# A change to a kernel

A Trainium2 kernel in raw Bass. Each change is traced through the code before it is run; then its result is given, and at the end why.

## The inputs

The reference program's inputs, by name, type and shape:

~~~text
x: float32 [32, 64, 512]
ctx_768: float32 [32, 512, 384]
mask_BxS2_bf1: bool [32, 512]
L0_xattn_Wq: float32 [512, 512]
L0_xattn_Wk: float32 [384, 512]
L0_xattn_Wv: float32 [384, 512]
L0_xattn_Wo: float32 [512, 512]
L0_attn_wq: float32 [512, 512]
L0_attn_wk: float32 [512, 512]
L0_attn_wv: float32 [512, 512]
L0_attn_wo: float32 [512, 512]
L0_ffn_w_router: float32 [512]
L0_ffn_W1: float32 [512, 2048]
L0_ffn_b1: float32 [2048]
L0_ffn_W2: float32 [2048, 512]
L0_ffn_b2: float32 [512]
~~~

## The kernel

This version passes the check below. Parts that the changes do not touch are left out, as marked.

~~~python
from contextlib import ExitStack
import numpy as np
import concourse.bass as bass
from concourse import mybir
F32 = mybir.dt.float32
F32R = mybir.dt.float32r
U8 = mybir.dt.uint8
U32 = mybir.dt.uint32
ALU = mybir.AluOpType
ACT = mybir.ActivationFunctionType
AX_X = mybir.AxisListType.X
P = 128
# ... lines 13 to 25 left out
def perceiver_layer(nc, x, ctxT, mask, wq, wk, wv, wo, aq, ak, av, ao, router, w1, b1, w2, b2,
                    cos_tab, sin_tab, causal, same_in, before_in, fold_in, slot_in, row_in, out):
    B, SQ, D = x.shape
    _, C, SK = ctxT.shape
    HD = D // HEADS
    DT, CT, KT = D // P, C // P, SK // P
    G = B * SQ // P
    BPG = P // SQ
    CH = 4
# ... lines 35 to 41 left out
    with stack:
# ... lines 43 to 47 left out
        psum = stack.enter_context(nc.psum_tensor("psum", [P, 8, 512], F32))
        bank = [psum[:, i, :] for i in range(8)]
# ... lines 50 to 425 left out
        def layer_norm(act, t):
            act.wait_ge(s3_cu, 1 if isinstance(t, int) and t < G - 2 else 2)
            act.activation(xn3[:], tok[:, bass.ds(t, 1), :].rearrange("p a n -> p (a n)"), ACT.Identity,
                           bias=sh3[:, bass.ds(t, 1)], scale=rs3[:, bass.ds(t, 1)]).then_inc(s3_xn, 1)
# ... lines 430 to 633 left out
        def act_start(act):
# ... lines 635 to 645 left out
            def high(c, k):
# ... lines 647 to 664 left out
            for k in range(DT):
                high(0, k)
            weight(2)
            weight(3)
            for c in range(NCH):
                if c + 1 < NCH:
                    deviation(c + 2, CH * (c + 2), slice(0, CH))
                    normalize(c + 2, CH * (c + 1), CH * (c + 2))
                    high(c + 1, 0)
                    high(c + 1, 1)
# ... lines 675 to 680 left out
                if c + 1 < NCH:
                    high(c + 1, 2)
                    high(c + 1, 3)
# ... lines 684 to 810 left out
        def act_cross(act):
# ... lines 812 to 814 left out
            def second_tokens():
                act.wait_ge(s3_XT, 1)
                layer_norm(act, 1)
            def third_tokens():
                act_x(act, 2, 2, bank[5])
                layer_norm(act, 3)
            def tile(g, first, last):
                for q in range(GPT - 1 if last else GPT):
# ... lines 823 to 831 left out
                    if last and q == 1:
                        act.wait_ge(s_cx, 2 * B)
                        layer_norm(act, 0)
            tiles(act, tile)
            act_x(act, 1, 1, bank[2])
            layer_norm(act, 2)
# ... lines 838 to 885 left out
        same, before, fold = m("same", [P, P], F32), m("before", [P, SQ], F32), m("fold", [P, SQ], F32)
# ... lines 887 to 892 left out
        s4_c, s4_on = sem("p4_const"), sem("p4_ones")
# ... lines 894 to 930 left out
        s3_XT, s3_xh, s3_xl = sem("p3_XT"), sem("p3_xh"), sem("p3_xl")
# ... lines 932 to 934 left out
        s3_S, s3_ms, s3_mx, s3_su, s3_ex = sem("p3_S"), sem("p3_ms"), sem("p3_mx"), sem("p3_su"), sem("p3_ex")
        s3_sm, s3_rc, s3_pn = sem("p3_sum"), sem("p3_rc"), sem("p3_pn")
        s3_PT, s3_pa = sem("p3_PT"), sem("p3_pa")
        s3_zero, s3_sq, s3_pX = sem("p3_zero"), sem("p3_squares"), sem("p3_pX")
        s3_PV, s3_oa, s3_od, s3_Wo, s3_x = sem("p3_PV"), sem("p3_oa"), sem("p3_od"), sem("p3_Wo"), sem("p3_x")
        def has(t):
            return not isinstance(t, int) or 0 <= t < G
# ... lines 942 to 960 left out
        def project_values(pe, b, ph):
            pair, e = ph // 2 % 2, ph % 2
            return project(pe, b, x3_h[pair][:, e], x3_l[pair][:, e], vw_h, vw_l)
        def pe_x(pe, t, place):
# ... lines 965 to 967 left out
            ins.then_inc(s3_XT, 1)
# ... lines 969 to 974 left out
        TURNED = G - 3
        def scores_by_batch(pe, ph):
            pair, e = ph // 2 % 2, ph % 2
# ... lines 978 to 985 left out
        def scores(pe, ph):
            pair, e = ph // 2 % 2, ph % 2
            for n in range(DT):
                for b in range(BPG):
                    q, c = slice(b * SQ, (b + 1) * SQ), (n // 2 * BPG + b) * SQ
                    for r in range(4):
                        ins = pe.matmul(bank[4 + r][n % 2 * SQ:(n % 2 + 1) * SQ, c:c + SQ],
                                        q_T[pair][head_rows(r), n, e, q], k_T[pair][head_rows(r), n, e, q],
                                        start=True, stop=True, tile_position=(r * HD, n % 2 * SQ))
            return ins
        def probabilities(pe, buf, h):
            for r in range(4):
                ins = pe.transpose(bank[h][:, r * P:(r + 1) * P],
                                   sm[:, buf, r, h, :, :].rearrange("p b k -> p (b k)"), ident[:])
            return ins
        def values(pe, buf, first_bank=0):
            for n in range(DT):
                for r in range(4):
                    for b in range(BPG):
                        rows, h = slice(b * SQ, (b + 1) * SQ), n * P + r * HD
                        ins = pe.matmul(bank[first_bank + b][head_rows(r), n * SQ:(n + 1) * SQ], v_s[rows, buf, h:h + HD],
                                        pT[rows, n // 2, r, n % 2, :], start=True, stop=True,
                                        tile_position=(b * SQ, r * HD))
            return ins
        def exchanged_values(pe, t, buf):
            pe.wait_ge(s3_pX, 64 * t + 64)
            settle(pe)
            for n in range(DT):
                for r in range(4):
                    for b in range(BPG):
                        rows, h = slice(b * SQ, (b + 1) * SQ), n * P + r * HD
                        ins = pe.matmul(bank[b][head_rows(r), n * SQ:(n + 1) * SQ], v_s[rows, buf, h:h + HD],
                                        pX[rows, :, r * DT + n, :], start=True, stop=True,
                                        tile_position=(b * SQ, r * HD))
            ins.then_inc(s3_PV, 1)
        def units(t):
            return has(t + 2)
        def pe_before_last(pe, t, ph):
            nxt = 1 - ph % 2
            pe.wait_ge(s3_aq, G)
            pe.wait_ge(s3_ak, G)
            pe.wait_ge(s3_ms, t)
            scores(pe, ph).then_inc(s3_S, 1)
# ... lines 1029 to 1045 stand in the diff
            par, nxt, pair = ph % 2, 1 - ph % 2, 1 - ph // 2
            w_h, w_l = (kw_h, kw_l) if par else (qw_h, qw_l)
            if isinstance(t, int) and t == G - 2:
                pe_before_last(pe, t, ph)
                return
            scores_sooner = isinstance(t, int) and t < 2
            if units(t):
                tokens = t + 3 if par else t + 4
                pe.wait_ge(s3_xl, min(tokens, G) if isinstance(t, int) else tokens)
                pe.wait_ge(s3_rq, 2 * t + 4)
                at_least(pe, s3_x, t - 2)
                if isinstance(t, int) and t == 2:
                    pe.wait_ge(s3_v, t + 1)
                project_pair(pe, bank[2], pair, w_h, w_l, (0, 1)).then_inc(s3_Q, 1)
            if scores_sooner:
                pe.wait_ge(s3_aq, 2)
                pe.wait_ge(s3_ak, 2)
                at_least(pe, s3_ms, t)
                if t == 0:
                    pe.wait_ge(s_x1, G + 1)
                scores_by_batch(pe, ph).then_inc(s3_S, 1)
            if units(t):
                pe.wait_ge(s3_xl, min(t + 4, G) if isinstance(t, int) else t + 4)
                pe.wait_ge(s3_rk, 2 * t + 4)
                pe.wait_ge(s3_v, t + 1)
                project_pair(pe, bank[3], pair, w_h, w_l, (2,))
            if has(t + 4):
                at_least(pe, s3_od, t - 1)
                pe_x(pe, t + 4, bank[0])
            if units(t):
                project_pair(pe, bank[3], pair, w_h, w_l, (3,)).then_inc(s3_K, 1)
            if not scores_sooner:
                pe.wait_ge(s3_aq, t + 2)
                pe.wait_ge(s3_ak, t + 2)
                at_least(pe, s3_ms, t)
                if isinstance(t, int) and t >= TURNED:
# ... lines 1082 to 1087 stand in the diff
                    pe.wait_ge(s3_wd, 1)
                pe.wait_ge(s3_od, t - 1)
                output_projection(pe, par).then_inc(s3_Wo, 1)
            if isinstance(t, int) and t == 1:
                pe.wait_ge(s3_rq, 2 * t + 6)
            elif not (isinstance(t, int) and t == 0):
                pe.wait_ge(s3_rk, min(2 * t + 6, 2 * G) if isinstance(t, int) else 2 * t + 6)
            if isinstance(t, int) and t == 0:
                pe.wait_ge(s3_v, 1)
            project_values(pe, bank[values_bank(t + 1)], ph + 1).then_inc(s3_V, 1)
            if has(t - 1):
                pe.wait_ge(s3_v, t + 1 if isinstance(t, int) and t == 1 else t)
# ... lines 1100 to 1105 stand in the diff
        def o_block(buf, first_bank=0):
            src = psum[:, first_bank:first_bank + BPG, 0:DT * SQ].rearrange("p b (n q) -> p b n q", n=DT)
            return src, o_h[:, buf].rearrange("p n b q -> p b n q"), o_l[:, buf].rearrange("p n b q -> p b n q")
        def p_place(h):
            return pT[:, h].rearrange("p r c q -> p (r c q)")
        def x_part(x, ph):
            return x[ph // 2 % 2][:, ph % 2].rearrange("p n c -> p (n c)")
        def act_x(act, t, ph, place):
            act.wait_ge(s3_XT, t + 1)
            at_least(act, s3_V, t - 3)
            act.activation(x_part(x3_h, ph), place, ACT.Copy).then_inc(s3_xh, 1)
        def act_exponential(act, t, par):
            act.wait_ge(s3_su, t + 1)
            s_ = sm[:, par].rearrange("p a b c d -> p (a b c d)")
            act.activation(s_, s_, ACT.Exp).then_inc(s3_ex, 1)
        def act3(act, t, ph):
            par = ph % 2
            copy = lambda o, i: act.activation(o, i, ACT.Copy)
            if has(t):
                act.wait_ge(s3_V, t + 1)
                at_least(act, s3_PV, t - 1)
                copy(v_s[:, par, :], bank[values_bank(t)]).then_inc(s3_v, 1)
            if has(t - 2):
                at_least(act, s3_Wo, t - 3)
                act.wait_ge(s3_PV, t - 1)
                src, high, _ = o_block(par)
# ... lines 1132 to 1147 stand in the diff
                copy(ow_h[:], ow_r[:]).then_inc(s3_wa, 1)
# ... lines 1149 to 1173 stand in the diff
        SWAP = [i ^ 1 for i in range(32)]
        by_position = lambda x: x.rearrange("p (u q) -> p u q", q=SQ)
        UNIT = 2 * 2 * BPG
        def rotate(dve, place, h, rotated):
            dve.tensor_tensor(by_position(r_cos[h][:]), by_position(place),
                              rope[:, 0:1, :].broadcast_to([P, UNIT, SQ]), ALU.mult).then_inc(rotated, 1)
            dve.stream_shuffle(r_sin[h][:], place, SWAP).then_inc(rotated, 1)
        def rotate_low(dve, t):
            dve.wait_ge(s3_Q, t + 3)
            at_least(dve, s3_aq, t + 2)
            rotate(dve, bank[2], 0, s3_rq)
        def rotate_high(dve, t):
            dve.wait_ge(s3_K, t + 3)
            at_least(dve, s3_ak, t + 2)
            rotate(dve, bank[3], 1, s3_rk)
        def pool_rotate(pool, t, ph, h, rotated, done):
            x = (k_T if ph % 2 else q_T)[1 - ph // 2]
            pool.wait_ge(rotated, 2 * t + 6)
            settle(pool)
            pool.tensor_tensor(by_position(r_sin[h][:]), by_position(r_sin[h][:]),
                               rope[:, 1:2, :].broadcast_to([P, UNIT, SQ]), ALU.mult).then_inc(s3_am, 1)
            pool.wait_ge(s3_am, 2 * t + 5 + h)
            at_least(pool, s3_S, t)
            settle(pool)
            pool.tensor_tensor(x[:, 2 * h:2 * h + 2].rearrange("p m t n -> p (m t n)"), r_cos[h][:], r_sin[h][:],
                               ALU.add).then_inc(done, 1)
        def next_stats(dve, t):
            dve.wait_ge(s3_x, t + 1)
            settle(dve)
            dve.bn_stats(st1[:], one_tile(t)).then_inc(s4_st, 1)
            dve.wait_ge(s4_st, t + 1)
            settle(dve)
            dve.bn_aggr(mv1[:, 0, :], st1[:]).then_inc(s4_ag, 1)
            dve.wait_ge(s4_ag, t + 1)
            dve.tensor_copy(mv3[:, bass.ds(t, 1), :], mv1[:]).then_inc(s4_mv, 1)
        def last_stats(dve, t):
            dve.wait_ge(s3_x, t + 1)
            dve.wait_ge(s4_mv, t)
            dve.bn_stats(st1[:], tok[:, t, :]).then_inc(s4_st, 1)
            dve.wait_ge(s4_st, t + 1)
            dve.bn_aggr(mv3[:, t, :], st1[:]).then_inc(s4_mv, 1)
        def act_deviations(act, tiles):
            act.wait_ge(s4_mv, tiles.stop)
            act.activation(rs3[:, tiles], mv3[:, tiles, 1], ACT.Sqrt, bias=epsb[:]).then_inc(s4_sd, 1)
        def dve_deviations(dve, tiles, done):
            dve.wait_ge(s4_sd, done + 1)
            dve.reciprocal(rs3[:, tiles], rs3[:, tiles]).then_inc(s4_rs, 1)
            dve.wait_ge(s4_rs, done + 1)
            dve.scalar_tensor_tensor(out=nmr[:, tiles], in0=mv3[:, tiles, 0], scalar=-1.0, in1=rs3[:, tiles],
                                     op0=ALU.mult, op1=ALU.mult).then_inc(s4_nm, 1)
        FIRST, MIDDLE, REST = slice(0, 2 * CH), slice(2 * CH, 3 * CH), slice(3 * CH, G)
        def dve_x(dve, t, ph, place):
            dve.wait_ge(s3_xh, t + 1)
            dve.tensor_tensor(x_part(x3_l, ph), place, x_part(x3_h, ph).bitcast(F32), ALU.subtract).then_inc(s3_xl, 1)
        def dve_mask(dve, par):
            return dve.scalar_tensor_tensor(out=sm[:, par].rearrange("p r l b k -> p r (l b k)"),
                                            in0=psum[:, 4:8, 0:4 * SQ], scalar=SCALE,
                                            in1=cmask[:].rearrange("p (a u) k -> p a (u k)", a=1)
                                            .broadcast_to([P, 4, 4 * SQ]), op0=ALU.mult, op1=ALU.add)
        def dve_o(dve, tile, buf, first_bank=0):
            src, high, low = o_block(buf, first_bank)
            dve.wait_ge(s3_oa, tile + 1)
            dve.tensor_tensor(low, src, high.bitcast(F32), ALU.subtract).then_inc(s3_od, 1)
        def dve_sum(dve, t, par):
            dve.wait_ge(s3_ex, t + 1)
            dve.tensor_reduce(rc3[:, 0, :], sm[:, par].rearrange("p n l b k -> p (n l b) k"), AX_X,
                              ALU.add).then_inc(s3_sm, 1)
            dve.wait_ge(s3_sm, t + 1)
            at_least(dve, s3_pn, t)
            dve.reciprocal(rc3[:, 1, :], rc3[:, 0, :]).then_inc(s3_rc, 1)
        def dve_max3(dve, t, par):
            dve.wait_ge(s3_ms, t + 1)
            at_least(dve, s3_su, t)
            dve.tensor_reduce(mx3[:], sm[:, par].rearrange("p n l b k -> p (n l b) k"), AX_X, ALU.max).then_inc(s3_mx, 1)
        def dve_masked(dve, t, par):
            dve.wait_ge(s3_S, t + 1)
            if isinstance(t, int) and t - 2 >= TURNED:
                dve.wait_ge(s3_PT, 2 * (t - 2 - TURNED) + 2)
            else:
                at_least(dve, s3_sq, 2 * t - 2)
            dve_mask(dve, par).then_inc(s3_ms, 1)
        def dve_squares(dve, t, par):
            by_block = sm[:, par].rearrange("p r l b (j k) -> p (r l b) j k", j=2)
            dve.wait_ge(s3_pn, t + 1)
            settle(dve)
            at_least(dve, s3_PV, t)
            for j, place in ((0, squares[:]), (1, pX[:, 1])):
                dve.transpose(place, by_block[:, :, j, :]).then_inc(s3_sq, 1)
# ... lines 1262 to 1272 stand in the diff
            par = ph % 2
            if isinstance(t, int) and t == G - 2:
                dve_before_last(dve, t, par)
                return
            scores_sooner = isinstance(t, int) and t < 2
            if has(t - 2):
                dve_o(dve, t - 2, par)
            if scores_sooner and has(t - 1):
                dve_squares(dve, t - 1, 1 - par)
            if units(t):
                rotate_low(dve, t)
            if scores_sooner:
                dve_masked(dve, t, par)
                dve_max3(dve, t, par)
            elif has(t - 1):
                dve_squares(dve, t - 1, 1 - par)
            if has(t + 4):
                dve_x(dve, t + 4, ph, bank[0])
            if units(t):
                rotate_high(dve, t)
            if not scores_sooner:
                dve_masked(dve, t, par)
# ... lines 1295 to 1316 stand in the diff
        def pool_subtract(pool, t, par):
            s_ = sm[:, par].rearrange("p n l b k -> p (n l b) k")
            pool.wait_ge(s3_mx, t + 1)
            settle(pool)
            pool.tensor_tensor(s_, s_, mx3[:].rearrange("p (u a) -> p u a", a=1).broadcast_to([P, HEADS, SQ]),
                               ALU.subtract).then_inc(s3_su, 1)
        def pool3(pool, t, ph):
            par = ph % 2
            sooner = isinstance(t, int) and t < 2
            if units(t):
                pool_rotate(pool, t, ph, 0, s3_rq, s3_aq)
            if sooner:
                pool_subtract(pool, t, par)
            if units(t):
# ... lines 1331 to 1339 stand in the diff
            pool.tensor_tensor(s_, s_, rc3[:, 1, :].rearrange("p (u a) -> p u a", a=1)
                               .broadcast_to([P, HEADS, SQ]), ALU.mult).then_inc(s3_pn, 1)
        def steps(eng, step, end):
            for t in range(end):
                step(eng, t, t % 4)
        KB = 1024
        SLOT_OF = (3, 0, 1, 2)
        XN = len(SLOT_OF)
        m = Map(nc, wo_at)
        made = m("made", [P, 4, D], F32)
        hid = m("hid", [P, 2, 4 * P], F32)
        hid_h = m("hid_h", [P, 2, 4 * P], F32R)
        assert m.at <= kk_at
        m = Map(nc, kk_at)
        xn4 = m("xn4", [P, XN, CH, D], F32)
        xn4_rows = xn4[:].rearrange("p c t n -> p (c t) n")
        xs_l = m("xs_l", [P, DT, ST * P], F32R)
        DEEP = 4
        w_h, w_l = m("w_h", [P, DEEP, 2, D], F32R), m("w_l", [P, DEEP, 2, D], F32R)
        hid_l = m("hid_l", [P, 2, 4 * P], F32R)
        dg_even = m("dg0", [P, CH, SQ], F32)
        assert m.at <= ctx_at, (m.at, ctx_at)
        dots = [Map(nc, after_xw)("dots0", [P, D], F32), Map(nc, ctx_end + 4 * 4 * D)("dots1", [P, D], F32)]
        m = Map(nc, base)
        kept = m("kept", [P, 4, D], F32)
        xs_h = m("xs_h", [P, DT, ST * P], F32R)
        assert m.at <= wo_at
        m = Map(nc, ctx_at)
        dg = [dg_even, m("dg1", [P, CH, SQ], F32)]
        junk = m("junk", [P, 2 * CH, SQ], F32)
        oh = m("oh", [P, 2, CH, P], F32)
        r1, r2 = m("r1", [P, G], F32), m("r2", [P, G], F32)
        last_raw = m("w_r3", [P, 2, D], F32)
        assert m.at <= ctx_at + 24 * KB
        m = Map(nc, masks_end)
        w_r = [m("w_r0", [P, 2, D], F32)]
        m = Map(nc, kw_h_at)
        w_r += [m("w_r1", [P, 2, D], F32), m("w_r2", [P, 2, D], F32), last_raw]
        assert m.at <= kw_h_at + 4 * DT * D
        s4_xn = sem("p4_xn")
        s4_s, s4_dg, s4_R, s4_eq = sem("p4_s"), sem("p4_dg"), sem("p4_R"), sem("p4_eq")
# ... lines 1381 to 1394 left out
        def store_passed(sp, t):
            q, i = t // TPC, t % TPC // 2
            if t % 2 == 0 and q:
                sp.wait_ge(s5_passed[i], 32 * q)
            sp.wait_ge(s4_tk, t + 1)
            sp.dma_start(outt[:, t, :], tok[:, t, :]).then_inc(s5_passed[i], 16)
        def fetch_kept(pool, q, i):
            j = 4 * q + i
            pool.wait_ge(s4_oc, j // 2 + 1)
            pool.wait_ge(s5_passed[i], 32 * (q + 1))
            if q and i == 0:
                pool.wait_ge(s5_made, 4 * q)
                for n in range(4):
                    pool.wait_ge(s5_out[n], 16 * q)
            pool.indirect_dma_start(kept[:, i, :], None, out_rows[0:(q + 1) * TPC * P, :],
                                    bass.IndirectOffsetOnAxis(ap=rows_of[:, j:j + 1], axis=0)).then_inc(s5_kept[i], 16)
        def place_made(pool, q, i):
            j = 4 * q + i
            pool.wait_ge(s5_made, j + 1)
            pool.indirect_dma_start(out_rows, bass.IndirectOffsetOnAxis(ap=rows_of[:, j:j + 1], axis=0),
                                    made[:, i, :], None).then_inc(s5_out[i], 16)
        def load(sp, f, n, e):
            at_least(sp, s5_wl, n - DEEP + 1)
            settle(sp)
            sp.dma_start(w_r[e][:, 0, :], w1[bass.ds(f, 1), :, :].rearrange("a p n -> p (a n)")).then_inc(s5_w[e], 16)
            sp.dma_start(w_r[e][:, 1, :], w2[bass.ds(f, 1), :, :].rearrange("a p n -> p (a n)")).then_inc(s5_w[e], 16)
        def split_high(act, n, e):
            act.wait_ge(s5_w[e], 32 * (n // DEEP + 1) if isinstance(n, int) else (n - e) * (32 // DEEP) + 32)
            at_least(act, s5_Y, n - DEEP + 1)
            act.activation(w_h[:, e], w_r[e][:], ACT.Copy).then_inc(s5_wh, 1)
        def split_low(pool, n, e):
            pool.wait_ge(s5_wh, n + 1)
            settle(pool)
            pool.tensor_tensor(w_l[:, e], w_r[e][:], w_h[:, e].bitcast(F32), ALU.subtract).then_inc(s5_wl, 1)
        def ffn_tiles(eng, step, after):
            for q in range(SC):
                for f in range(DEEP):
                    step(f, q * FF + f, f, q)
                with eng.Fori(1, FF // DEEP - 1) as h:
                    for e in range(DEEP):
                        step(DEEP * h + e, q * FF + DEEP * h + e, e, q)
# ... lines 1436 to 1442 stand in the diff
            dve.wait_ge(s4_xn, n + 1)
            at_least(dve, s4_s, n - 1)
            dve.tensor_tensor_reduce(dots[n % 2][:], xn4[:, SLOT_OF[n // CH], n % CH, :], router_sb[:], 1.0, 0.0,
                                     ALU.mult, ALU.add, s_all[:, n:n + 1]).then_inc(s4_s, 1)
        def dve_diagonal(dve, c):
            dve.wait_ge(s4_s, CH * c + CH)
            if c >= 2:
                dve.wait_ge(s4_R, c - 1)
            dve.tensor_tensor(dg[c % 2][:], fold[:].rearrange("p (a n) -> p a n", a=1).broadcast_to([P, CH, SQ]),
                              s_all[:, c * CH:(c + 1) * CH].rearrange("p (t a) -> p t a", a=1)
                              .broadcast_to([P, CH, SQ]), ALU.mult).then_inc(s4_dg, 1)
        def dve_scores(dve, c):
            for t in range(CH):
                dve_dot(dve, CH * c + t)
            dve_diagonal(dve, c)
        def dve_rank(dve, c):
            for h in range(2):
                dve_compare(dve, c, (2 * h, 2 * h + 1))
                dve_one_hot(dve, c, (2 * h, 2 * h + 1))
        def dve_compare(dve, c, tiles):
            dve.wait_ge(s4_R, c + 1)
            for t in tiles:
                row, own = bank4(c, 0)[:, t * SQ:(t + 1) * SQ], s_all[:, c * CH + t:c * CH + t + 1]
                dve.scalar_tensor_tensor(out=junk[:, 2 * t, :], in0=row, scalar=own, in1=ones[:],
                                         op0=ALU.is_gt, op1=ALU.mult, accum_out=r1[:, CH * c + t:CH * c + t + 1]).then_inc(s4_eq, 1)
                dve.scalar_tensor_tensor(out=junk[:, 2 * t + 1, :], in0=row, scalar=own, in1=before[:],
                                         op0=ALU.is_equal, op1=ALU.mult, accum_out=r2[:, CH * c + t:CH * c + t + 1]).then_inc(s4_eq, 1)
        def dve_one_hot(dve, c, tiles):
            dve.wait_ge(s4_eq, 2 * (CH * c + tiles[-1] + 1))
            if c >= 2:
                dve.wait_ge(s4_T, c - 1)
            for t in tiles:
                n = CH * c + t
                dve.tensor_scalar(oh[:, c % 2, t, :], slot_no[:, t % 2, :], r1[:, n:n + 1], r2[:, n:n + 1],
                                  ALU.subtract, ALU.is_equal).then_inc(s4_oh, 1)
        def dve_low(dve, c, h):
            dve.wait_ge(s4_gh, 2 * c + h + 1)
            at = slice((2 * c + h) * P, (2 * c + h + 1) * P)
            dve.tensor_tensor(xs_l[:, :, at], bank4(c, 1 + h).rearrange("p (k n) -> p k n", k=DT),
                              xs_h[:, :, at].bitcast(F32), ALU.subtract).then_inc(s4_gl, 1)
        def act_normalize(act, c, tiles=range(CH)):
            for t in tiles:
                n = CH * c + t
                act.activation(xn4[:, SLOT_OF[c], t, :], tok[:, n, :], ACT.Identity, bias=nmr[:, n:n + 1],
                               scale=rs3[:, n:n + 1]).then_inc(s4_xn, 1)
        def act_high(act, c, h):
            act.wait_ge(s4_G, 2 * c + h + 1)
            at = slice((2 * c + h) * P, (2 * c + h + 1) * P)
            act.activation(xs_h[:, :, at], bank4(c, 1 + h).rearrange("p (k n) -> p k n", k=DT),
                           ACT.Copy).then_inc(s4_gh, 1)
# ... lines 1493 to 1497 left out
        def pe_spread(pe, c):
            pe.wait_ge(s4_dg, c + 1)
            if c >= 2:
                pe.wait_ge(s4_oc, 2)
                pe.wait_ge(s4_gl, 2 * c)
            pe.matmul(bank4(c, 0)[:, 0:CH * SQ], same[:], dg[c % 2][:].rearrange("p a n -> p (a n)"),
                      start=True, stop=True).then_inc(s4_R, 1)
# ... lines 1505 to 1527 left out
        LAST = G - 1
        PAR = LAST % 2
        first_hidden = bank[4]
        def hidden_part(pe, place, e, cols):
            there = slice(cols.start % (4 * P), cols.start % (4 * P) + cols.stop - cols.start)
            for k in range(DT):
                for i, (w, y) in enumerate(((w_h, xs_h), (w_l, xs_h), (w_h, xs_l))):
                    ins = pe.matmul(place[:, there], w[:, e, 0, k * P:(k + 1) * P], y[:, k, cols],
                                    start=(k == 0 and i == 0), stop=(k == DT - 1 and i == PRODUCTS - 1))
            return ins
        def pe_end(pe):
            pe.wait_ge(s3_x, LAST - 2)
            pe_gather(pe, 0, 0)
            pe.wait_ge(s3_ms, G)
            pe_gather(pe, 0, 1)
            pe.wait_ge(s3_pn, LAST)
            pe.wait_ge(s3_od, LAST - 1)
            for h in range(2):
                probabilities(pe, 1 - PAR, h).then_inc(s3_PT, 1)
            pe.wait_ge(s3_v, G)
            output_projection(pe, PAR).then_inc(s3_Wo, 1)
            pe.wait_ge(s3_pa, 2 * (LAST - TURNED))
            values(pe, 1 - PAR).then_inc(s3_PV, 1)
            pe_spread(pe, 1)
            pe_slots(pe, 0)
            pe.wait_ge(s3_od, LAST)
            output_projection(pe, 1 - PAR, bank[6]).then_inc(s3_Wo, 1)
            pe.wait_ge(s3_pn, G)
            for h in range(2):
                probabilities(pe, PAR, h).then_inc(s3_PT, 1)
            pe.wait_ge(s3_x, LAST - 1)
            pe_gather(pe, 1, 0)
            pe.wait_ge(s4_gl, 2)
            pe.wait_ge(s5_wl, 1)
            hidden_part(pe, first_hidden, 0, slice(0, 2 * P))
            pe.wait_ge(s3_pa, 2 * (G - TURNED))
            values(pe, PAR).then_inc(s3_PV, 1)
            pe_gather(pe, 1, 1)
            pe.wait_ge(s4_oc, 1)
            pe_slots(pe, 1)
            pe.wait_ge(s3_x, LAST)
            pe.wait_ge(s3_od, G)
            output_projection(pe, PAR, bank[6]).then_inc(s3_Wo, 1)
        def act_end(act):
            copy = lambda o, i: act.activation(o, i, ACT.Copy)
# ... lines 1573 to 1586 stand in the diff
            act_deviations(act, MIDDLE)
            split_high(act, 1, 1)
            act.activation(warm, epsb[:], ACT.Gelu_apprx_tanh)
            for h in range(2):
                act.wait_ge(s3_PT, 2 * (LAST - TURNED) + 1 + h)
                copy(p_place(h), bank[h]).then_inc(s3_pa, 1)
            act_high(act, 1, 0)
            act.wait_ge(s3_Wo, LAST - 1)
            act.wait_ge(s3_PV, G)
            src, high, _ = o_block(PAR)
            copy(high, src).then_inc(s3_oa, 1)
            act_high(act, 1, 1)
            split_high(act, 2, 2)
            act.wait_ge(s4_nm, 2)
            act_normalize(act, 2)
        def dve_end(dve):
# ... lines 1603 to 1622 stand in the diff
            dve_low(dve, 1, 0)
# ... lines 1624 to 1629 stand in the diff
            add(LAST, bank[6])
            last_stats(dve, LAST)
        with nc.Block() as block:
            @block.sync
            def _(sp):
                sp_start(sp)
                sp_cross(sp)
                sp.dma_start(router_sb[:], router.rearrange("(a n) -> a n", a=1).broadcast_to([P, D]))\
                    .then_inc(s4_c, 16)
                sp.dma_start(same[:], same_in).then_inc(s4_c, 16)
                sp.dma_start(before[:], before_in).then_inc(s4_c, 16)
                sp.dma_start(fold[:], fold_in).then_inc(s4_c, 16)
                sp.dma_start(slot_no[:], slot_in).then_inc(s4_c, 16)
                sp.dma_start(row_score[:, 0, :], row_in).then_inc(s4_c, 16)
                sp.dma_start(b1_sb[:], b1).then_inc(s4_c, 16)
                sp.dma_start(b2_sb[:], b2.rearrange("(a n) -> a n", a=1).broadcast_to([P, D])).then_inc(s4_c, 16)
                sp.wait_ge(s3_zero, 1)
                for t in range(TURNED):
                    sp.wait_ge(s3_sq, 2 * t + 2)
                    for b in range(BPG):
                        for i in range(2):
                            sp.dma_start(pX[b * SQ:b * SQ + HD, i].rearrange("p u k -> p (u k)"),
                                         squares[b * SQ + i * HD:b * SQ + (i + 1) * HD].rearrange("p u k -> p (u k)"))\
                                .then_inc(s3_pX, 16)
                    if t == TURNED - 2:
                        sp.wait_ge(s3_XT, G)
                        load(sp, 0, 0, 0)
                sp.wait_ge(s3_K, G)
                sp.wait_ge(s3_PV, G - 2)
                for f in range(1, DEEP):
                    load(sp, f, f, f)
                sp.wait_ge(s4_G, 2 * NCH // SC)
                for n in range(SC * FF):
                    q, f = n // FF, n % FF
                    if n >= DEEP:
                        load(sp, f, n, n % DEEP)
                    if f >= FF - TPC:
                        store_passed(sp, TPC * q + f - (FF - TPC))
                for i in range(4):
                    sp.wait_ge(s5_passed[i], 32 * SC)
                    sp.wait_ge(s5_out[i], 16 * SC)
            @block.gpsimd
            def _(pool):
                pool_start(pool)
                pool_cross(pool)
                pool.memset(ones[:], 1.0).then_inc(s4_on, 1)
# ... lines 1676 to 1686 left out
                def split(f, n, e, q):
# ... lines 1688 to 1692 left out
                    if isinstance(n, int) and n == 2:
                        pool.wait_ge(s3_PV, G)
# ... lines 1695 to 1712 left out
            def _(dve):
# ... lines 1714 to 1717 left out
                between = {0: lambda: (dve_scores(dve, 2), dve_deviations(dve, REST, 2)),
                           1: lambda: dve_rank(dve, 2),
                           3: lambda: (dve_low(dve, 2, 0), dve_low(dve, 2, 1), dve_slots(dve, 2)),
                           FF - 4: lambda: dve_scores(dve, 3),
                           FF - 3: lambda: dve_rank(dve, 3),
                           FF - 1: lambda: (dve_low(dve, 3, 0), dve_low(dve, 3, 1), dve_slots(dve, 3))}
# ... lines 1724 to 1757 left out
            def _(act):
# ... lines 1759 to 1765 left out
                def rest():
                    act.wait_ge(s4_nm, 3)
                    act_normalize(act, 3)
# ... lines 1769 to 1772 left out
                between = {0: deviations, 1: rest,
                           3: lambda: (act_high(act, 2, 0), act_high(act, 2, 1)),
                           FF - 3: lambda: weights(slice(0, 6), 3),
                           FF - 1: lambda: (act_high(act, 3, 0), act_high(act, 3, 1)),
# ... lines 1777 to 1789 left out
            def _(pe):
# ... lines 1791 to 1794 left out
                between = {0: lambda: (pe.wait_ge(s4_oc, 2), pe.wait_ge(s3_x, G)),
                           1: lambda: pe_spread(pe, 2),
# ... lines 1797 to 1804 left out
                def step(f, n, e, q):
# ... lines 1806 to 1827 left out
                    if isinstance(n, int) and n == FF - 4:
                        pe_spread(pe, 3)
# ... lines 1830 to 1879 left out
~~~

## The check

Each version is built for the chip and then run in the instruction-level simulator with its race detector on. The run must end, and the outputs must be finite and agree with the reference within bounds. A version can fail by a data race, a semaphore race, a deadlock, NaN or inf, wrong values, a read of memory that it has not written, or a refusal by the build. The simulator fills memory that was never written with NaN and refuses most reads of bytes that still belong to an earlier tile.

## Change 1, to the kernel above

~~~diff
--- before.py
+++ after.py
@@ -1029,17 +1029,15 @@
             pe.wait_ge(s3_rq, 2 * G)
             pe.wait_ge(s3_x, t - 2)
             project_values(pe, bank[2], ph + 1).then_inc(s3_V, 1)
-            pe.wait_ge(s3_ms, t + 1)
-            pe_spread(pe, 0)
             pe.wait_ge(s3_rk, 2 * G)
             pe.wait_ge(s3_od, t - 1)
             output_projection(pe, ph % 2, bank[3]).then_inc(s3_Wo, 1)
+            pe.wait_ge(s3_ms, t + 1)
+            scores(pe, ph + 1).then_inc(s3_S, 1)
             pe.wait_ge(s3_pn, t)
             pe.wait_ge(s3_v, t + 1)
             for h in range(2):
                 probabilities(pe, nxt, h).then_inc(s3_PT, 1)
-            pe.wait_ge(s4_eq, 2 * CH)
-            scores(pe, ph + 1).then_inc(s3_S, 1)
             pe.wait_ge(s3_pa, 2 * (t - TURNED))
             values(pe, nxt).then_inc(s3_PV, 1)
         def pe3(pe, t, ph):
@@ -1082,6 +1080,9 @@
                     scores(pe, ph).then_inc(s3_S, 1)
                 else:
                     scores_by_batch(pe, ph).then_inc(s3_S, 1)
+            if isinstance(t, int) and t == G - 3:
+                pe.wait_ge(s3_od, t - 1)
+                pe_spread(pe, 0)
             if has(t - 2):
                 pe.wait_ge(s3_rq, min(2 * t + 6, 2 * G) if isinstance(t, int) else 2 * t + 6)
                 if isinstance(t, int) and t == 2:
@@ -1100,6 +1101,8 @@
                 at_least(pe, s3_od, t - 1)
                 if has(t + 4):
                     pe.wait_ge(s3_xl, t + 5)
+                if isinstance(t, int) and t == G - 3:
+                    pe.wait_ge(s4_eq, 2 * CH)
                 exchanged_values(pe, t - 1, nxt)
         def head_rows(r):
             return slice(r * HD, (r + 1) * HD)
@@ -1132,16 +1135,23 @@
                 copy(high, src).then_inc(s3_oa, 1)
             if isinstance(t, int) and t == G - 2:
                 act_exponential(act, t - 1, 1 - par)
+                act_exponential(act, t, par)
+                for h in range(2):
+                    act.wait_ge(s3_PT, 2 * (t - 1 - TURNED) + 1 + h)
+                    copy(p_place(h), bank[h]).then_inc(s3_pa, 1)
+                act.wait_ge(s3_Wo, t - 2)
+                act.wait_ge(s3_PV, t)
+                src, high, _ = o_block(1 - par)
+                copy(high, src).then_inc(s3_oa, 1)
+            if has(t + 4):
+                act.wait_ge(s3_XT, t + 4)
+                layer_norm(act, t + 4)
+            if isinstance(t, int) and t == G - 4:
+                act_normalize(act, 0, (1, 2, 3))
+            if isinstance(t, int) and t == G - 3:
                 split_high(act, 0, 0)
                 act.wait_ge(s3_K, G)
                 act_normalize(act, 1)
-            if has(t + 4):
-                act.wait_ge(s3_XT, t + 4)
-                layer_norm(act, t + 4)
-            if isinstance(t, int) and t == G - 3:
-                act_normalize(act, 0, (1, 2))
-            if isinstance(t, int) and t == G - 3:
-                act_normalize(act, 0, (3,))
             if isinstance(t, int) and t == 0:
                 act.wait_ge(s3_w[3], 16)
                 act.wait_ge(s_Wo, G)
@@ -1149,25 +1159,14 @@
                 act.wait_ge(s3_mv, G)
                 act.activation(rs3[:, G - 2:G], mv3[:, G - 2:G, 1], ACT.Sqrt, bias=epsb[:]).then_inc(s3_sd, 1)
                 act.activation(warm, epsb[:], ACT.Exp)
-            if isinstance(t, int) and t == G - 2:
-                act.wait_ge(s3_PV, t - 1)
-                for h in range(2):
-                    act.wait_ge(s3_PT, 2 * (t - 1 - TURNED) + 1 + h)
-                    copy(p_place(h), bank[h]).then_inc(s3_pa, 1)
-            if isinstance(t, int) and t == G - 4:
+            if isinstance(t, int) and t == G - 5:
                 act_deviations(act, FIRST)
                 act.activation(warm, epsb[:], ACT.Exp)
-            if isinstance(t, int) and t == G - 2:
-                act_exponential(act, t, par)
-                act.wait_ge(s3_Wo, t - 2)
-                act.wait_ge(s3_PV, t)
-                src, high, _ = o_block(1 - par)
-                copy(high, src).then_inc(s3_oa, 1)
             if has(t + 4):
                 act_x(act, t + 4, ph, bank[0])
             if has(t) and not (isinstance(t, int) and t >= G - 3):
                 act_exponential(act, t, par)
-            if isinstance(t, int) and t == G - 4:
+            if isinstance(t, int) and t == G - 5:
                 act.wait_ge(s3_wd, 1)
                 act.wait_ge(s4_nm, 1)
                 act_normalize(act, 0, (0,))
@@ -1262,11 +1261,9 @@
         def dve_before_last(dve, t, par):
             dve_o(dve, t - 2, par)
             dve_masked(dve, t, par)
+            dve_max3(dve, t, par)
             dve_sum(dve, t - 1, 1 - par)
-            dve_max3(dve, t, par)
-            dve.wait_ge(s4_on, 1)
-            dve_compare(dve, 0, range(CH))
-            dve_one_hot(dve, 0, range(CH))
+            dve_dot(dve, CH)
             dve.wait_ge(s3_Wo, t - 1)
             dve.tensor_tensor(one_tile(t - 2), bank[3], one_tile(t - 2), ALU.add).then_inc(s3_x, 1)
         def dve3(dve, t, ph):
@@ -1295,22 +1292,29 @@
                 dve_max3(dve, t, par)
             if isinstance(t, int) and t == 1:
                 shifts(dve, slice(G - 2, G), 2)
+            if isinstance(t, int) and t == G - 5:
+                dve_deviations(dve, FIRST, 0)
+            if isinstance(t, int) and t == G - 4:
+                dve.wait_ge(s4_c, 16 * 8)
+                dve_dot(dve, 0)
+                dve_dot(dve, 1)
             if isinstance(t, int) and t == G - 3:
-                dve.wait_ge(s4_c, 16 * 8)
-                for n in range(CH - 1):
-                    dve_dot(dve, n)
-            if isinstance(t, int) and t == G - 4:
-                dve_deviations(dve, FIRST, 0)
+                dve.wait_ge(s4_on, 1)
+                dve_compare(dve, 0, range(CH))
             if has(t - 2):
                 dve.wait_ge(s3_Wo, t - 1)
                 dve.tensor_tensor(one_tile(t - 2), bank[2], one_tile(t - 2), ALU.add).then_inc(s3_x, 1)
             if isinstance(t, int) and t == G - 3:
-                dve_dot(dve, CH - 1)
-                dve_diagonal(dve, 0)
+                dve_one_hot(dve, 0, range(CH))
             else:
                 if has(t - 2):
                     next_stats(dve, t - 2)
+                if isinstance(t, int) and t == G - 4:
+                    dve_dot(dve, 2)
+                    dve_dot(dve, 3)
                 dve_sum(dve, t, par)
+                if isinstance(t, int) and t == G - 4:
+                    dve_diagonal(dve, 0)
             if isinstance(t, int) and t == 1:
                 dve.wait_ge(s3_wa, 1)
                 dve.tensor_tensor(ow_l[:], ow_r[:], ow_h[:].bitcast(F32), ALU.subtract).then_inc(s3_wd, 1)
@@ -1331,9 +1335,14 @@
                 pool_rotate(pool, t, ph, 1, s3_rk, s3_ak)
             if not sooner:
                 pool_subtract(pool, t, par)
-            if isinstance(t, int) and t == G - 2:
+            if isinstance(t, int) and t == G - 3:
                 pool.wait_ge(s4_oh, CH)
                 split_low(pool, 0, 0)
+                return
+            if isinstance(t, int) and t == G - 2:
+                pool_divide(pool, t - 1, 1 - par)
+            pool_divide(pool, t, par)
+        def pool_divide(pool, t, par):
             s_ = sm[:, par].rearrange("p n l b k -> p (n l b) k")
             pool.wait_ge(s3_rc, t + 1)
             settle(pool)
@@ -1436,7 +1445,7 @@
                 for f in range(FF - DEEP, FF):
                     step(f, q * FF + f, f % DEEP, q)
                 after(q)
-        BANKS_OF = [(7, 3, 4, 5), (7, 2, 3, 5), (2, 3, 2, 3), (2, 3, 2, 3)]
+        BANKS_OF = [(1, 3, 4, 5), (7, 2, 3, 5), (2, 3, 2, 3), (2, 3, 2, 3)]
         def bank4(c, i):
             return bank[BANKS_OF[c][i]]
         def dve_dot(dve, n):
@@ -1573,14 +1582,14 @@
             act.wait_ge(s3_V, G)
             act.wait_ge(s3_PV, LAST - 1)
             copy(v_s[:, PAR, :], bank[2]).then_inc(s3_v, 1)
+            act_high(act, 0, 0)
+            act_high(act, 0, 1)
             for h in range(2):
                 act.wait_ge(s3_PT, 2 * (LAST - 1 - TURNED) + 1 + h)
                 copy(p_place(h), bank[h]).then_inc(s3_pa, 1)
             act.wait_ge(s3_su, G)
             last = sm[:, PAR].rearrange("p a b c d -> p (a b c d)")
             act.activation(last, last, ACT.Exp).then_inc(s3_ex, 1)
-            act_high(act, 0, 0)
-            act_high(act, 0, 1)
             act.wait_ge(s3_PV, LAST)
             src, high, _ = o_block(1 - PAR)
             copy(high, src).then_inc(s3_oa, 1)
@@ -1603,20 +1612,21 @@
             def add(tile, place):
                 dve.wait_ge(s3_Wo, tile + 1)
                 dve.tensor_tensor(one_tile(tile), place, one_tile(tile), ALU.add).then_inc(s3_x, 1)
+            dve.wait_ge(s3_rc, LAST - 1)
             dve_sum(dve, LAST - 1, 1 - PAR)
             dve_masked(dve, LAST, PAR)
             dve_o(dve, LAST - 2, PAR)
             dve_max3(dve, LAST, PAR)
-            for n in range(CH, 2 * CH):
+            dve_low(dve, 0, 0)
+            dve_low(dve, 0, 1)
+            for n in range(CH + 1, 2 * CH):
                 dve_dot(dve, n)
             dve_diagonal(dve, 1)
+            dve.wait_ge(s3_rc, LAST)
+            dve_sum(dve, LAST, PAR)
+            dve_o(dve, LAST - 1, 1 - PAR)
             add(LAST - 2, bank[2])
-            last_stats(dve, LAST - 4)
-            dve_o(dve, LAST - 1, 1 - PAR)
-            dve_sum(dve, LAST, PAR)
             dve_rank(dve, 1)
-            dve_low(dve, 0, 0)
-            dve_low(dve, 0, 1)
             dve_slots(dve, 0)
             add(LAST - 1, bank[6])
             dve_deviations(dve, MIDDLE, 1)
@@ -1624,6 +1634,7 @@
             dve_o(dve, LAST, PAR)
             dve_low(dve, 1, 1)
             dve_slots(dve, 1)
+            last_stats(dve, LAST - 4)
             last_stats(dve, LAST - 3)
             last_stats(dve, LAST - 2)
             last_stats(dve, LAST - 1)
~~~

### Trace

1. The diff in its order.
 - pe_before_last: pe_spread(0) and the s4_eq wait leave; scores(ph+1) moves ahead of probabilities.
 - pe3 at G-3: waits s3_od, then pe_spread(0); waits s4_eq 2*CH before exchanged_values.
 - act3: both exponentials, the pT copies and the o copy gather at the top of G-2. Normalize and deviations of FIRST move one step earlier; split_high(0) and normalize(1) go to G-3.
 - dve_before_last: max3 before sum; compare and one_hot leave; dve_dot(CH) enters.
 - dve3: deviations at G-5, dots and diagonal at G-4, compare and one_hot at G-3.
 - pool3: split_low at G-3 with a return; pool_divide is split out and run twice at G-2.
 - BANKS_OF[0][0] goes from 7 to 1.
 - act_end: act_high(0, .) moves ahead of the pT copies.
 - dve_end: low(0, .) earlier, sum(LAST) earlier, dots from CH+1, last_stats(LAST-4) moved to after dve_slots(1).

2. Numbers. CH = 4, and BANKS_OF and SLOT_OF each have four entries. The chunks run up to dve_scores(3) and act_normalize(3), so G = 16, LAST = 15 and TURNED = 13. FIRST = 0:8, MIDDLE = 8:12, REST = 12:16. `steps` is a Python range, so t is an int and the branches for 11, 12, 13 and 14 are really taken.

3. Is bank 1 free for pe_spread(0) at t = 13? It last held exchanged_values(11), issued in pe3(12). Its readers are ACT's o copy and dve_o(11), the latter at the start of dve3(13), which brings s3_od to 12. The new wait is `s3_od, t - 1` = 12, and dve_o itself follows s3_oa. Bank 1 is next written by exchanged_values(12), behind s4_eq 8, when dve_compare has read all four rows. The bank is covered.

4. Does t = 13 form a circle? pe_spread(0) waits s4_dg 1, which dve_diagonal(0) raises at the end of dve3(12). Its dots 0..3 need s4_xn 4: ACT gives tile 0 at t = 11 and tiles 1, 2, 3 near the top of act3(12). DVE then does compare(0) after masked(13) and max3(13); PE issues the scores before the spread, so DVE gets there. PE waits s4_eq only after output_projection and project_values, so the DVE add that needs s3_Wo is not blocked either. No circle.

5. Pool and ACT at t = 13. Pool subtracts, waits s4_oh 4 (one_hot(0), same DVE step), then s5_wh 1. ACT raises that in act3(13) after the v and o copies. Its input load is issued by SP after the step t = TURNED-2 = 11. ACT then waits s3_K 16, which project_pair of pe3(13) gives; that needs s3_v 14, raised at the top of act3(13). These close.

6. Step t = 14. DVE: o(12), masked(14), max3(14), sum(13), dot(4). ACT: exp(13) after s3_su 14, from pool3(13); then exp(14) after s3_su 15, from pool_subtract(14) which needs s3_mx 15, raised before sum(13). Pool then divides 13 on s3_rc 14. The divide of 14 waits s3_rc 15 from dve_end's first sum, whose own pn wait is 14, met by the first divide. PE: scores(15), then pn 14, probabilities, pa 2, values(13), PV 14. ACT's o copy waits PV 14. All proceed.

7. Bank 3 at t = 14 takes output_projection after s3_od 13. dve_o(12) follows ACT's o copy, which stands after the v copy in ACT's queue; the Trainium skill states that ACT is strict FIFO. values_bank is left out. The rk wait in front of project_values fits bank 3. Closed as far as the printed lines go.

8. dve_end start. dve_low(0, 0) and (0, 1) wait s4_gh 1 and 2. act_high(0, .) waits s4_G; pe_gather(0, 0) needs s3_x 13, from the add of tile 12 in dve_before_last, and pe_gather(0, 1) needs s3_ms 16, from masked(15), ahead of dve_low on DVE. ACT's high copies no longer stand behind the pT copies. Good.

9. Moving last_stats(LAST-4): who waits on s4_mv? next_stats(t-2) runs for each t up to 12, covering tiles 0..10, so s4_mv reaches 11. At t = 13 the `if` branch skips it, and dve_before_last has no stats. Tile 11 = LAST-4 therefore comes only from `last_stats(dve, LAST - 4)`, which itself waits s4_mv 11 and brings it to 12; this agrees with the counting.

10. `act_deviations(act, MIDDLE)` in act_end does `act.wait_ge(s4_mv, tiles.stop)`, which is 12. It raises s4_sd to 2. In dve_end, `dve_deviations(dve, MIDDLE, 1)` waits `s4_sd, done + 1` = 2. New DVE order: add(14), dve_deviations(MIDDLE), dve_low(1, 0), dve_o(15), dve_low(1, 1), dve_slots(1), then last_stats(11). The old order had last_stats(11) right after add(LAST-2), ahead of the deviations.

11. Could another increment lift s4_mv to 12? The printed incrementers are next_stats and last_stats only, both on DVE, and last_stats's threshold of exactly t leaves no room for an extra one. Could the queue pass the wait? DVE is strict FIFO in the Trainium skill's account, and the wait is on its sequencer. ACT stands at s4_mv 12 with the value 11; DVE stands at s4_sd 2 with the value 1. Each needs what lies behind the other's wait. PE, with s3_PV 16 and s3_x still ahead, stops as well.

12. Other places, briefly. rs3[:, FIRST] is rewritten at t = 11, after its phase-3 readers of tiles 0..7. xn4 slot 3 is written one step earlier; the overlaid map is left out, so a hazard there is only possible.

13. Weighing: the bank move, the pool split and the t = 13 chain all close. The s4_mv / s4_sd circle between ACT and DVE holds on every schedule. The forecast is a run that never ends, stuck in act_end and dve_end.

Verdict before the run: it deadlocks (chance of passing: 3 in 100).

### Result

The version deadlocked.

~~~text
DeadlockException: Deadlock detected!
simulate(): machine quiescent with 54 timeline(s) still parked — deadlock:
  core 0 I-1219: parked on SemWait { wait: SyncWait { sync_type: semaphore, id: 230, ant_name: Some("p5_wh"), wait_mode: sem_ge_imm, wait_value: Some(2), wait_reg: None }, receive_overhead_ns: 8 }
  core 0 I-2788: parked on SemWait { wait: SyncWait { sync_type: semaphore, id: 180, ant_name: Some("p4_sd"), wait_mode: sem_ge_imm, wait_value: Some(2), wait_reg: None }, receive_overhead_ns: 7 }
  core 0 I-3899: parked on SemWait { wait: SyncWait { sync_type: semaphore, id: 179, ant_name: Some("p4_mv"), wait_mode: sem_ge_imm, wait_value: Some(12), wait_reg: None }, receive_overhead_ns: 8 }
[cut]
~~~

## Trying a fix

Steps 10 and 11 found this fault: the message parks one wait on `p4_mv` at 12 and one on `p4_sd` at 2. The `p5_wh` wait at 2 fits `split_low` behind ACT's `split_high(act, 1, 1)`; the message is cut thereafter. Tile 11's statistics must precede `dve_deviations(dve, MIDDLE, 1)`.

~~~diff
--- before.py
+++ after.py
@@ -1627,4 +1627,5 @@
             dve_o(dve, LAST - 1, 1 - PAR)
             add(LAST - 2, bank[2])
+            last_stats(dve, LAST - 4)
             dve_rank(dve, 1)
             dve_slots(dve, 0)
@@ -1635,5 +1636,4 @@
             dve_low(dve, 1, 1)
             dve_slots(dve, 1)
-            last_stats(dve, LAST - 4)
             last_stats(dve, LAST - 3)
             last_stats(dve, LAST - 2)
~~~

`last_stats(dve, LAST - 4)` waits only for `s3_x` 12 and `s4_mv` 11, both already due, so it brings `s4_mv` to 12 before DVE waits for `s4_sd` 2. The next statistics wait for 12 and keep the count ordered. It again follows `add(LAST - 2, bank[2])` directly, as before the change. The remaining risk is a race that the deadlock hid, from the earlier writes of `xn4` or `xs_h` over left-out maps. Chance of passing: 83 in 100.

The patched version passed the check.

The run confirms that the moved `last_stats(dve, LAST - 4)` was the fault and that no left-out overlay of `xn4` or `xs_h` fails in the simulator; the patched version was not run on a chip. The try's word "only" leaves out one wait: `last_stats` also waits for `s4_st` at 12, which its own `bn_stats` raises. The patch cures the cycle. It gives up one part of the change, the postponing of tile 11's statistics. By the printed waits, a call just ahead of `dve_deviations(dve, MIDDLE, 1)` would also serve, but no run tested it.

## Why change 1 failed

An engine's increment that stands behind its own wait cannot help another engine reach the increment on which that wait depends. The rule comes from the code's queue order. Before the change, `last_stats(dve, LAST - 4)` stood right after `add(LAST - 2, bank[2])`, ahead of the deviations. A chip would hang too, though that is not run; the Trainium skill's page "Debugging Trainium Hangs" names unsatisfiable semaphore waits as a cause.

The trace in hindsight. The forecast was right. Steps 9, 10 and 11 decided it, and their counts and queue orders hold. One reason in step 11 does not hold: `wait_ge` passes at any larger count, so the threshold t does not rule out an extra increment. The message does, since it parks the wait for `p4_mv` at 12. Step 2 inferred G = 16 from the chunk tables; the printed threshold 12 is `3 * CH` and confirms only CH = 4. Steps 7 and 12 left `values_bank` and the overlay of `xn4` open, and step 8 rests partly on the left-out body of `pe_gather`. The deadlock alone does not settle these; the patched version leaves those lines unchanged and met no fault in the simulator.

To carry over. When a change moves an instruction that raises a semaphore later on one engine's queue, recount that semaphore up to every wait on another engine, and check that the moved increment does not stand behind a wait which that other engine satisfies only afterwards.
